# A change to a kernel

A Trainium2 kernel in raw Bass. Each change is traced through the code before it is run; then its result is given, and at the end why.

## The inputs

The reference program's inputs, by name, type and shape:

~~~text
L0_attn_x: float32 [4, 2048, 256]
L0_attn_w_qkv: float32 [768, 256]
L0_attn_w_out: float32 [256, 256]
L0_ffn_w_router: float32 [8, 256]
L0_ffn_w_gate: float32 [512, 256]
L0_ffn_w_down: float32 [8, 256, 512]
L0_c: float32 [4, 256]
L0_wmod: float32 [256, 1536]
~~~

## The kernel

This version passes the check below. Parts that the changes do not touch are left out, as marked.

~~~python
from contextlib import ExitStack
import concourse.bass as bass
from concourse import mybir
F32 = mybir.dt.float32
BF16 = mybir.dt.bfloat16
F32R = mybir.dt.float32r
I32 = mybir.dt.int32
ALU = mybir.AluOpType
ACT = mybir.ActivationFunctionType
AX_X = mybir.AxisListType.X
P = 128
D = 256
DC = D // P
# ... lines 14 to 22 left out
TILES = TOK // P
GT = 4
GROUPS = TILES // GT
GW = GT * P
# ... lines 27 to 38 left out
def adaln_block(nc, x, wqkv, wo, wr, wg, wd, c, wmod, out, xe, mod_rows):
    with ExitStack() as ctx:
# ... lines 41 to 46 left out
        X = sb("X", [P, TILES, D])
# ... lines 48 to 51 left out
        hT = sb("hT", [P, 2, DC, GW], F32R)
# ... lines 53 to 59 left out
        OTs = sb("OTs", [P, GT, P])
        An = sb("An", [P, H, DH])
        ATs = sb("ATs", [P, DC, P])
        og = sb("og", [P, D])
# ... lines 64 to 74 left out
        before = sb("before", [P, P], BF16)
# ... lines 76 to 87 left out
        st1 = sb("st1", [P, GT, 6])
        mv1 = sb("mv1", [P, GT, 2])
        vp1 = sb("vp1", [P, GT])
        rs1 = sb("rs1", [P, GT])
        nm1 = sb("nm1", [P, GT])
        nb1 = sb("nb1", [P, GT])
        st2 = sb("st2", [P, GT, 6])
        mv2 = sb("mv2", [P, GT, 2])
        vp2 = sb("vp2", [P, GT])
        rs2 = sb("rs2", [P, GT])
        nm2 = sb("nm2", [P, GT])
        nb2 = sb("nb2", [P, GT])
# ... lines 100 to 139 left out
        hT_raw = N1[:].rearrange("p t d -> p (t d)").rearrange("p (c n) -> p c n", c=DC)
# ... lines 141 to 144 left out
        hid = [[a[:, k * 1024:(k + 1) * 1024].rearrange("p (f n) -> p f n", f=FC) for k in range(2)]
               for a in (qs_flat, hT[:].rearrange("p a c n -> p (a c n)"))]
# ... lines 147 to 159 left out
        OB = ps("OB")
# ... lines 161 to 178 left out
        bn1 = sem("bn1")
        ag1 = sem("ag1")
        vpe1 = sem("vpe1")
# ... lines 182 to 189 left out
        h_raw = sem("h_raw")
        h_hi = sem("h_hi")
# ... lines 192 to 199 left out
        av_done = sem("av_done")
        ot_done = sem("ot_done")
        on_full = sem("on_full")
# ... lines 203 to 208 left out
        og_done = sem("og_done")
        x1_done = sem("x1_done")
        bn2 = sem("bn2")
        ag2 = sem("ag2")
        vpe2 = sem("vpe2")
        pow2 = sem("pow2")
        rstd2 = sem("rstd2")
# ... lines 216 to 250 left out
        def at_least(eng, s, n):
            if not (isinstance(n, int) and n <= 0):
                eng.wait_ge(s, n)
        def run_slots(eng, slot, early=None, early_at=1):
            for it in (-1, 0, 1):
                for j in range(8):
                    slot(it, j, it * 8 + j)
                    if early and it == -1 and j == early_at:
                        early()
            with eng.Fori(2, TILES // 8 - 1) as it:
                for j in range(8):
                    slot(it, j, 24 + j)
            for it in (TILES // 8 - 1, TILES // 8):
                for j in range(8):
                    slot(it, j, it * 8 + j)
            for j in range(2):
                slot(TILES // 8 + 1, j, TILES + 8 + j)
        def tile_ok(n):
            return 0 <= n < TILES
        def group_ok(n):
            return 0 <= n < GROUPS
# ... lines 272 to 276 left out
        def _(sp):
            xg = x.rearrange("(g t p) d -> g p t d", t=GT, p=P)
            sp.dma_start(X[:, 0:GT, :], xg[0]).then_inc(x_in[0], 16)
            sp.dma_start(X[:, GT:2 * GT, :], xg[1]).then_inc(x_in[1], 16)
# ... lines 281 to 285 left out
            with sp.Fori(1, GROUPS // 2) as i:
                for k in range(2):
                    sp.wait_ge(x_in[k], i * 16)
                    sp.dma_start(X[:, bass.ds(i * (2 * GT) + k * GT, GT), :],
                                 x[bass.ds((i * 2 + k) * GW, GW), :].rearrange("(t p) d -> p t d", p=P)
                                 ).then_inc(x_in[k], 16)
            def leave(i, k):
                g = i * 2 + k
                sp.wait_ge(x1_done, g * GT + GT)
                sp.dma_start(out[bass.ds(g * GW, GW), :].rearrange("(t p) d -> p t d", p=P),
                             X[:, bass.ds(g * GT, GT), :]).then_inc(stored, 16)
                at_least(sp, sent[k], i * 128)
                sp.dma_start(Hrow[:, k, :, D + 4:ROW],
                             mod_rows[bass.ds(i // 2, 1), 3 * D:4 * D].unsqueeze(1).to_broadcast([P, GT, D])
# ... lines 300 to 303 left out
            with sp.Fori(1, GROUPS // 2) as i:
                for k in range(2):
                    leave(i, k)
            def load_wd(ep, k, n):
# ... lines 308 to 310 left out
                sp.dma_start(WD_raw[k].rearrange("p f n -> p (f n)"),
                             wd[bass.ds((ep * 2 + k) * P, P), :]).then_inc(wd_in[k], 16)
            sp.wait_ge(last_rows, 1)
            sp.wait_ge(h2t_done, 2 * GROUPS)
            load_wd(0, 0, 0)
            for k in range(2):
                sp.wait_ge(sent[k], 128 * (GROUPS // 2))
            sp.wait_ge(av_done, TILES)
            sp.wait_ge(route, NR * GROUPS)
            def load_rows(ep, s, n):
# ... lines 321 to 323 left out
                sp.dma_start(Xr[s % BS],
                             xe[bass.ds(S * BW, BW), :].rearrange("(a p) r -> p a r", p=P)
# ... lines 326 to 335 left out
        def _(pool):
# ... lines 337 to 376 left out
            def breather(k):
                pool.tensor_tensor(idle[:, k:k + 1], mhalf[:, 0:1], mhalf[:, 0:1], ALU.add).then_inc(breath, 1)
            def slot_(it, j, n):
                T = it * 8 + j
                G = it * 2 + j // 4
                gn, q, gp, tp = n // 4, j % 4, (j // 4) % 2, j % 2
                leaving = q < 2 and group_ok(gn - 3)
                if leaving and q == 0:
                    at_least(pool, rested, G - 3)
                    pool.wait_ge(gb_in[1 - gp], 16 * ((it - 1) if gp == 0 else it))
                    pool.wait_ge(route, NR * (G - 3) + NR)
                    pool.tensor_tensor(idle[:, 5:6], mhalf[:, 0:1], mhalf[:, 0:1], ALU.add).then_inc(rested, 1)
                    if gn - 3 == GROUPS - 1:
# ... lines 390 to 392 left out
                def modulate():
                    hp = 1 - gp
                    if gn == 1 and q == 2:
                        pool.wait_ge(mb_in, 32)
                    b = halves(it, 0 if gp == 1 else 1)
                    if gn >= 3 and q == 2:
                        pool.wait_ge(sent[hp], 128 * ((it - 1) if gp == 0 else it))
                    pool.wait_ge(n2_ready, 4 * (G - 1) + 2 * (q - 1))
                    breather(2 * q - 4)
                    for t in (2 * q - 4, 2 * q - 3):
                        pool.tensor_tensor(Hrow[:, hp, t, 0:D], N2[:, t, :],
                                           MB[:, bass.ds(b, 1), 2, :].rearrange("p a d -> p (a d)"),
                                           ALU.mult).then_inc(h2_scaled, 1)
                    pool.wait_ge(h2_scaled, 4 * (G - 1) + 2 * (q - 1))
                    breather(2 * q - 3)
                    for t in (2 * q - 4, 2 * q - 3):
                        pool.tensor_tensor(Hrow[:, hp, t, 0:D], Hrow[:, hp, t, 0:D],
                                           MB[:, bass.ds(b, 1), 1, :].rearrange("p a d -> p (a d)"),
                                           ALU.add).then_inc(h2_done, 1)
                if q == 3 and group_ok(gn - 1) and gn != GROUPS:
                    modulate()
                def send(t):
                    for k in range(2):
                        pool.indirect_dma_start(
                            xe, bass.IndirectOffsetOnAxis(sloti[:, 1 - gp, k, t:t + 1], 0), Hrow[:, 1 - gp, t, :], None,
                            bounds_check=SLOTS - 1, oob_is_err=False).then_inc(sent[1 - gp], 16)
                if leaving and gn != GROUPS:
                    send(2 * q)
                if q == 0 and group_ok(gn + 1):
                    for cidx in range(DC):
# ... lines 423 to 443 stand in the diff
                    for t in range(GT):
                        send(t)
            pool.wait_ge(consts, N_CONST)
            run_slots(pool, slot_)
            def down_lo(ep, k):
                pool.wait_ge(wd_hi, ep * 2 + k + 1)
                pool.tensor_tensor(WD[k][1], WD_raw[k], WD[k][0].bitcast(F32), ALU.subtract).then_inc(wd_lo, 1)
            def give_back(ep, s, n):
                S = ep * (2 * BS) + s
                if s % BS == 2 and not (n >= 100 and s >= BS):
                    down_lo(*((ep, 1) if s < BS else (ep + 1, 0)))
                if s % BS == 0 and n >= 1:
                    pool.wait_ge(y_sent[0], 32 * (ep * BS + (s + 1) // 2))
                    pool.wait_ge(y_sent[1], 32 * (ep * BS + s // 2))
                pool.wait_ge(breath, 4 * (GROUPS - 1) + S)
                pool.wait_ge(ys_done, 2 * S + 2)
                breather(4)
                for a in range(2):
                    pool.indirect_dma_start(
                        out, bass.IndirectOffsetOnAxis(desti[s % 2][:, a:a + 1], 0), Ys[s % 2][:, a, :], None,
                        bounds_check=TOK - 1, oob_is_err=False, compute_op=ALU.add).then_inc(y_sent[s % 2], 16)
            down_lo(0, 0)
            pool.wait_ge(stored, 16 * GROUPS)
# ... lines 467 to 476 left out
        def _(act):
# ... lines 478 to 482 left out
            act.wait_ge(consts, N_CONST)
            act.dma_start(xe[:, 0:D + 4].rearrange("(p n) r -> p n r", p=P),
                          erow[:].to_broadcast([P, SLOTS // P, D + 4])).then_inc(init_out, 16)
            act.wait_ge(c_in, 32)
            act.activation(cS[:], cT[:], ACT.Silu).then_inc(c_silu, 1)
            act.wait_ge(mod_mm, 1)
            act.activation(saca[:, 0:DC, :], MA[:, 0:DC * BATCH].rearrange("p (a b) -> p a b", a=DC),
                           ACT.Copy).then_inc(mod_ev, 1)
            act.activation(saca[:, DC:2 * DC, :],
                           MA[:, DC * BATCH:2 * DC * BATCH].rearrange("p (a b) -> p a b", a=DC),
                           ACT.Copy, bias=1.0).then_inc(mod_ev, 1)
            act.wait_ge(w_in, 64)
            act.activation(w_qkv[:, 0], w_qkv_raw, ACT.Copy).then_inc(w_hi, 1)
            def early():
                act.activation(w_g[:, 0], w_g_raw, ACT.Copy).then_inc(w_hi, 1)
            def stage1_transposed(it, G, cidx, bcol):
                N = G + 1
                act.wait_ge(pj_full, 8 * N + 2)
# ... lines 501 to 511 stand in the diff
                if n_next == 0 and m == 0:
                    act.wait_ge(gate_fix, 5)
                if n_next >= 1 or m >= 2:
                    act.wait_ge(phi_done, 4 * N + m - 1)
                if n_next >= 2:
                    act.wait_ge(av_done, 4 * (N - 1))
                dst = QT if m < 2 else KT
                act.activation(EX[:, m % 2, :], PJ[m % 2][:], ACT.Exp)
                act.activation(dst[:, npar, m % 2, :], PJ[m % 2][:], ACT.Relu).then_inc(pj_read, 1)
            def normalise(dst, t, xt, rs, nb, s_ready):
                act.activation(dst, X[:, bass.ds(xt, 1), :].rearrange("p a d -> p (a d)"), ACT.Identity,
                               scale=rs[:, t:t + 1], bias=nb[:, t:t + 1]).then_inc(s_ready, 1)
            def ln2_norm(it, G, gn, gp):
                act.wait_ge(rstd2, G)
                if gn == GROUPS:
                    act.wait_ge(h_lo, 2 * GROUPS)
                elif gn >= 2:
                    act.wait_ge(h2_scaled, 4 * (G - 1))
                for t in range(GT):
                    normalise(N1[:, t, :] if gn == GROUPS else N2[:, t, :], t, (G - 1) * GT + t, rs2, nb2, n2_ready)
# ... lines 532 to 538 left out
            def take(dst, src, s_full, G):
                act.wait_ge(s_full, G - 1)
                act.activation(dst[:], src, ACT.Copy).then_inc(taken, 1)
            def next_tile_queries(T, q, gp, tp, n):
                q1, g1 = (q + 1) % 4, (gp if q < 3 else 1 - gp)
                act.wait_ge(phi_done, (T + 1 - q1) + 4)
                if n >= 1:
                    act.wait_ge(sc_full[0], 2 * T)
                    act.wait_ge(sc_full[1], 2 * T)
                for odd in range(2):
                    act.activation(QM[:, 1 - tp, odd], QT[:, g1, :, q1 * P:(q1 + 1) * P], ACT.Copy,
                                   scale=parity[:, odd:odd + 1]).then_inc(q_masked, 1)
            def stage1_v(G, u, npar, n_next):
                N = G + 1
                act.wait_ge(pj_full, 8 * N + u + 7)
                if n_next >= 2:
                    act.wait_ge(av_done, 4 * (N - 1))
                act.activation(VA[:, npar, 2 * u:2 * u + 2, :, 0:DH],
                               PJ[u][:].rearrange("p (t h e) -> p t h e", t=2, h=H),
                               ACT.Copy).then_inc(pj_read, 1)
            def slot_(it, j, n):
                T = it * 8 + j
                G = it * 2 + j // 4
                gn, q, gp = n // 4, j % 4, (j // 4) % 2
                npar, nx = 1 - gp, n // 4 + 1
                tp = j % 2
                stage1 = group_ok(nx)
# ... lines 566 to 581 stand in the diff
                        if gn >= 3:
                            act.wait_ge(lg_full, G - 2)
                        act.activation(h2T[:, cidx, :], PJ[cidx][:], ACT.Copy).then_inc(h2t_done, 1)
                if q == 0 and gn == GROUPS + 1:
                    act.wait_ge(sent[gp], 128 * (GROUPS // 2 - 1))
                    act.activation(Hrow[:, gp, :, 0:D], N1[:], ACT.Copy).then_inc(last_rows, 1)
                if tile_ok(n):
                    act.wait_ge(knt_full, T + 1)
                    at_least(act, state_full, T - 1)
                    act.activation(Kn[:, tp, :], MA[:, 0:D], ACT.Copy).then_inc(kn_done, 1)
                if stage1:
                    if q == 0:
                        bcol = halves(it, 0) if gp == 0 else halves(it, -1)
                        if isinstance(bcol, int):
# ... lines 596 to 601 stand in the diff
                        stage1_qk(G, 2, npar, nx)
                    else:
                        stage1_v(G, 0, npar, nx)
                if tile_ok(n - 1):
# ... lines 606 to 619 stand in the diff
                    elif q == 3:
                        stage1_v(G, 1, npar, nx)
                if q == 2 and group_ok(gn - 2):
                    g = G - 2
                    act.wait_ge(route, NR * g + 8)
                    act.activation(ee[:], lp[:], ACT.Exp).then_inc(gexp, 1)
                    act.activation(e12[:, 1, :], m2[:], ACT.Exp).then_inc(gexp, 1)
            act.wait_ge(dve_setup, 2)
            act.wait_ge(mod_ev, 2)
            run_slots(act, slot_, early, 4)
            def hidden(ep, s, n):
                S = ep * (2 * BS) + s
                for hh in range(2):
                    act.wait_ge(gate_full, 2 * S + hh + 1)
                    if n >= 2:
                        act.wait_ge(hid_lo, 2 * (S - 2) + hh + 1)
                        act.wait_ge(y_full, S - 1)
                    f = slice(2 * hh, 2 * hh + 2)
                    act.activation(hid_raw[s % 2][:, f, :], SC[hh].rearrange("p (f n) -> p f n", f=2),
                                   ACT.Silu).then_inc(silu_done, 1)
                    act.wait_ge(silu_done, 2 * S + hh + 1)
                    act.activation(hid[s % 2][0][:, f, :], hid_raw[s % 2][:, f, :], ACT.Copy).then_inc(hid_hi, 1)
            def slots_hi(ep, s, n):
# ... lines 643 to 646 left out
                act.activation(XT[s % 2][:, 0].rearrange("p c n -> p (c n)"), PJ[s % 2][:],
                               ACT.Copy).then_inc(xt_hi, 1)
            def down_hi(ep, k, n):
# ... lines 650 to 652 left out
                act.activation(WD[k][0], WD_raw[k], ACT.Copy).then_inc(wd_hi, 1)
# ... lines 654 to 673 left out
        def _(dve):
            dve.memset(VA[:], 1.0).then_inc(dve_setup, 1)
            dve.wait_ge(consts, N_CONST)
            dve.tensor_reduce(parity[:, 0:1], pairmask[:], AX_X, ALU.add).then_inc(gate_fix, 1)
            dve.wait_ge(gate_fix, 1)
            dve.tensor_scalar(parity[:, 1:2], parity[:, 0:1], -1.0, 1.0, ALU.mult, ALU.add).then_inc(dve_setup, 1)
            def early():
# ... lines 681 to 684 left out
                dve.tensor_scalar(mod12[:, 2, :], SC1m[:, 0, :], 1.0, None, ALU.add)
# ... lines 686 to 690 left out
                dve.wait_ge(gate_fix, 4)
                dve.tensor_scalar(tmp, tmp, 0.25, None, ALU.max).then_inc(mb_ev, 1)
                dve.wait_ge(mb_ev, 1)
                dve.scalar_tensor_tensor(gate, sgn, -1.0, tmp, ALU.add, ALU.mult).then_inc(gate_fix, 1)
                dve.wait_ge(gate_fix, 5)
                dve.wait_ge(w_hi, 2)
                dve.tensor_tensor(w_g[:, 1], w_g_raw, w_g[:, 0].bitcast(F32), ALU.subtract).then_inc(w_lo, 1)
            SC0m, SC1m = (SC[k][0:BATCH, :].rearrange("p (k d) -> p k d", k=2) for k in range(2))
            def masked_scores(T, pair, tp, n):
                dve.wait_ge(sc_full[pair], 2 * T + 2)
                if pair == 0 and n >= 2:
                    dve.wait_ge(av_done, T - 1)
                o = Sm[:, tp].rearrange("p (c f) i -> p c (f i)", c=DC)[:, :, 4 * pair * P:(4 * pair + 4) * P]
                dve.tensor_tensor(o.rearrange("p c (k w) -> p c k w", k=2),
                                  SCW[:, 2 * pair:2 * pair + 2, :].rearrange("p k (c w) -> p c k w", c=DC),
                                  tri[:].rearrange("p k i -> p (k i)").unsqueeze(1).unsqueeze(1)
                                  .to_broadcast([P, DC, 2, 2 * P]), ALU.mult).then_inc(sm_done, 1)
            def normalise_heads(T, between):
# ... lines 709 to 715 stand in the diff
                dve.wait_ge(rden_done, T)
                at_least(dve, at_full, T - 1)
                dve.tensor_tensor(An[:], on[:, :, 0:DH], rden[:].unsqueeze(2).to_broadcast([P, H, DH]),
                                  ALU.mult).then_inc(an_done, 1)
            def state(it, T, j):
                keep_it = carry[:].rearrange("p a b -> p (a b)")[:, bass.ds(it, 1)] if j == 7 else 1.0
                dve.wait_ge(state_full, T + 1)
                dve.scalar_tensor_tensor(Sbd[:, :, 0:SW], SB[:, 0:H * SW].rearrange("p (h w) -> p h w", h=H),
                                         keep_it, headmask[:], ALU.mult, ALU.mult).then_inc(sbd_done, 1)
            def phi(G, m, npar):
                N = G + 1
                dst = (QT if m < 2 else KT)[:, npar, m % 2, :]
                dve.wait_ge(pj_read, 6 * N + m + 1)
                dve.scalar_tensor_tensor(dst, dst, 1.0, EX[:, m % 2, :], ALU.add, ALU.min).then_inc(phi_done, 1)
            def ln_tail(st, mv, vp, nm, s_ag, s_vp, count):
                for t in range(GT):
                    dve.bn_aggr(mv[:, t, :], st[:, t, :]).then_inc(s_ag, 1)
                dve.wait_ge(s_ag, 4 * count)
                dve.tensor_scalar(nm[:].unsqueeze(2), mv[:, :, 0:1], -1.0, None, ALU.mult)
                dve.tensor_scalar(vp[:].unsqueeze(2), mv[:, :, 1:2], LN_EPS, None, ALU.add).then_inc(s_vp, 1)
            def ln1_stats(it, G, gp):
# ... lines 737 to 739 left out
                for t in range(GT):
                    dve.bn_stats(st1[:, t, :], X[:, bass.ds(L * GT + t, 1), :].rearrange("p a d -> p (a d)")
                                 ).then_inc(bn1, 1)
# ... lines 743 to 747 left out
            def choose(g, k):
                if k == 0:
                    dve.wait_ge(taken, 2 * g + 1)
                else:
                    dve.wait_ge(route, NR * g + k)
                if k == 0:
                    done(dve.tensor_reduce(lmax[:], lg[:], AX_X, ALU.max))
                elif k == 1:
                    done(dve.tensor_tensor(lp[:], lg[:], wide(lmax[:]), ALU.subtract))
                elif k == 2:
                    done(dve.tensor_scalar(lp[:], lp[:], -104.0, None, ALU.max))
                elif k == 3:
                    done(dve.scalar_tensor_tensor(cand[:], lp[:], 0.0, revb, ALU.is_equal, ALU.mult))
                elif k == 4:
                    done(dve.tensor_reduce(rk[:, 0, :], cand[:], AX_X, ALU.max))
                elif k == 5:
                    done(dve.tensor_tensor(oh[:, 0], revb, wide(rk[:, 0, :]), ALU.is_equal))
                elif k == 6:
                    done(dve.scalar_tensor_tensor(lp2[:], oh[:, 0], -1.0e30, lp[:], ALU.mult, ALU.add))
                elif k == 7:
                    done(dve.tensor_reduce(m2[:], lp2[:], AX_X, ALU.max))
                elif k == 8:
                    done(dve.tensor_tensor(cand[:], lp2[:], wide(m2[:]), ALU.is_equal))
                elif k == 9:
                    done(dve.tensor_tensor(cand[:], cand[:], revb, ALU.mult))
                elif k == 10:
                    done(dve.tensor_reduce(rk[:, 1, :], cand[:], AX_X, ALU.max))
                elif k == 11:
                    done(dve.tensor_tensor(oh[:, 1], revb, wide(rk[:, 1, :]), ALU.is_equal))
                elif k == 12:
                    done(dve.tensor_tensor(mask[:], oh[:, 0], oh[:, 1], ALU.add))
            def place(it, g, pg, gn, k):
# ... lines 780 to 783 left out
                elif k <= 8:
                    dve.wait_ge(route, NR * g + before_step[k])
                if k == 0:
                    done(dve.tensor_scalar(drop[:], pos[:], float(CAP), BIG, ALU.is_ge, ALU.mult))
                    done(dve.tensor_tensor(pbase[:], pos[:], base[:].unsqueeze(1).to_broadcast([P, GT, E]), ALU.add))
                    done(dve.tensor_reduce(msum[:], mask[:].rearrange("p t e -> p e t"), AX_X, ALU.add))
                    done(dve.tensor_reduce(esum[:], ee[:], AX_X, ALU.add))
                elif k == 1:
                    done(dve.tensor_tensor(pbase[:], pbase[:], drop[:], ALU.add))
                    done(dve.reciprocal(esum[:], esum[:]))
                    done(dve.tensor_tensor(macc[:], macc[:], msum[:], ALU.add))
                elif k == 2:
# ... lines 796 to 798 left out
                elif k == 3:
                    done(dve.tensor_reduce(slot[:], pick[:], AX_X, ALU.add))
                elif k == 4:
# ... lines 802 to 805 left out
                elif k == 5:
                    done(dve.tensor_reduce(esum[:], gk[:].rearrange("p k t -> p t k"), AX_X, ALU.add))
                elif k == 6:
                    done(dve.tensor_scalar(esum[:], esum[:], 1e-6, None, ALU.add))
                elif k == 7:
                    done(dve.reciprocal(esum[:], esum[:]))
                elif k == 8:
                    row = Hrow[:, pg].rearrange("p t r -> p r t")
                    done(dve.tensor_tensor(row[:, D:D + 2, :], gk[:],
                                           esum[:].unsqueeze(1).to_broadcast([P, 2, GT]), ALU.mult))
            def place_ids(it, pg):
                row = Hrow[:, pg].rearrange("p t r -> p r t")
                dve.tensor_scalar(row[:, D + 3:D + 4, :], rk[:, 0:1, :], -1.0, float(E), ALU.mult, ALU.add)
                dve.tensor_copy(row[:, D + 2:D + 3, :], tokf[:].unsqueeze(1))
            def slot_(it, j, n):
                T = it * 8 + j
                G = it * 2 + j // 4
                gn, q, gp = n // 4, j % 4, (j // 4) % 2
                npar = 1 - gp
# ... lines 825 to 839 stand in the diff
                    dve.wait_ge(mb_in, 32)
                if tile_ok(n):
                    masked_scores(T, 0, tp, n)
                    masked_scores(T, 1, tp, n)
                if q == 3 and group_ok(gn - 2):
# ... lines 845 to 866 stand in the diff
                    dve.wait_ge(op_full, T)
                    at_least(dve, x1_done, T - 1)
                    dve.tensor_tensor(og[:], MD[:, 0:D], MB[:, bass.ds(b, 1), 0, :].rearrange("p a d -> p (a d)"),
                                      ALU.mult).then_inc(og_done, 1)
                between()
                if tile_ok(n - 2):
                    dve.wait_ge(x1_done, T - 1)
                    dve.bn_stats(st2[:, (j - 2) % 4, :], X[:, bass.ds(T - 2, 1), :].rearrange("p a d -> p (a d)")
                                 ).then_inc(bn2, 1)
                if q == 1 and gn == GROUPS:
# ... lines 877 to 899 stand in the diff
                        dve.wait_ge(n2_ready, 4 * (G - 1) + t + 1)
                        dve.tensor_tensor(row, row, MB[:, BATCH - 1, 2, :], ALU.mult).then_inc(h2_scaled, 1)
                        dve.wait_ge(h2_scaled, 4 * (G - 1) + t + 1)
                        dve.tensor_tensor(row, row, MB[:, BATCH - 1, 1, :], ALU.add).then_inc(h2_done, 1)
                while small[0] < 13:
# ... lines 905 to 911 stand in the diff
                                  XT[par][:, 0].rearrange("p c n -> p (c n)").bitcast(F32),
                                  ALU.subtract).then_inc(xt_lo, 1)
            def hidden_lo(S, par):
                for hh in range(2):
                    f = slice(2 * hh, 2 * hh + 2)
                    dve.wait_ge(hid_hi, 2 * S + hh + 1)
                    dve.tensor_tensor(hid[par][1][:, f, :], hid_raw[par][:, f, :],
                                      hid[par][0][:, f, :].bitcast(F32), ALU.subtract).then_inc(hid_lo, 1)
            def slot_meta(ep, s, n):
                S, par = ep * (2 * BS) + s, s % 2
                t = bs[par]
                first, other, wa, wb, w = (t[:, 2 * i:2 * i + 2].unsqueeze(2) for i in range(5))
                row = Xr[s % BS]
                eno = eid[:, bass.ds(ep * 2 + s // BS, 1)]
                dve.wait_ge(rows_in[s % BS], 16 * (ep * 2 + s // BS + 1))
                dve.tensor_scalar(first, row[:, :, D + 3:D + 4], eno, None, ALU.is_equal).then_inc(meta, 1)
                if n >= 2:
                    dve.wait_ge(y_sent[par], 32 * (ep * BS + s // 2))
                dve.tensor_copy(desti[par][:].unsqueeze(2), row[:, :, D + 2:D + 3]).then_inc(meta, 1)
                dve.wait_ge(meta, 5 * S + 1)
                dve.tensor_scalar(other, first, -1.0, 1.0, ALU.mult, ALU.add).then_inc(meta, 1)
# ... lines 933 to 936 left out
                dve.tensor_tensor(w, wa, wb, ALU.add).then_inc(meta, 1)
# ... lines 938 to 963 left out
        def _(pe):
# ... lines 965 to 979 left out
            def scores(T, q, gp, tp):
# ... lines 981 to 983 left out
                at_least(pe, sm_done, 2 * T)
                at_least(pe, og_done, T - 1)
                at_least(pe, at_done, T - 1)
                for cc in range(DC):
                    for r in range(4):
                        rows = slice(32 * r, 32 * r + 32)
                        last = mm(SCW[:, r, cc * 2 * P:(cc + 1) * 2 * P], KT[rows, gp, cc, q * P:(q + 1) * P],
                                  QM[rows, tp, :, cc, :], start=True, stop=True)
                        if cc == DC - 1:
                            last.then_inc(sc_full[r // 2], 1)
            def head_rows(T, n):
                pe.wait_ge(ot_done, T)
                if tile_ok(n):
                    pe.wait_ge(sm_done, 2 * T + 1)
                else:
                    pe.wait_ge(og_done, T - 1)
                for i in range(4):
                    last = pe.transpose(MD[:, i * P:(i + 1) * P], OTs[:, i, :], ident[:])
                last.then_inc(on_full, 1)
# ... lines 1003 to 1007 left out
            def from_state(T, q, gp):
                at_least(pe, ot_done, T)
                at_least(pe, sbd_done, T)
                for i in range(4):
                    mm(OB[:, i * P:(i + 1) * P], Sbd[:, 4 * i:4 * i + 4, :].rearrange("p h w -> p (h w)"),
                       QT[:, gp, i // 2, q * P:(q + 1) * P], start=(i == 0), stop=False, skip_group_check=True)
            def from_tile(T, G, q, gp, tp, part):
# ... lines 1015 to 1017 left out
                for i in (part, part + 2):
                    for a in range(4):
                        h = 4 * i + a
                        last = mm(OB[32 * a:32 * a + SW, i * P:(i + 1) * P], VA[:, gp, q, h, :], Sm[:, tp, h, :],
                                  start=False, stop=(part == 1), skip_group_check=True)
                if part == 1:
                    last.then_inc(av_done, 1)
            def add_to_state(T, q, gp, tp, j):
# ... lines 1026 to 1030 left out
                for cc in range(DC):
                    last = mm(SB[:, cc * HC * SW:(cc + 1) * HC * SW].rearrange("p (h w) -> p h w", h=HC),
                              Kn[:, tp, cc * P:(cc + 1) * P], VA[:, gp, q, cc * HC:(cc + 1) * HC, 0:SW],
                              start=False, stop=True, skip_group_check=True)
                last.then_inc(state_full, 1)
            def attention_columns(T, n):
                pe.wait_ge(an_done, T)
                if tile_ok(n):
# ... lines 1039 to 1050 left out
            def stage1_transposes(G, gn):
                N = G + 1
                pe.wait_ge(n1_ready, 4 * N + 4)
                at_least(pe, pj_read, 6 * N)
                if group_ok(gn - 2):
                    pe.wait_ge(h2t_done, 2 * (G - 2) + 2)
                for cc in range(DC):
                    for t in range(GT):
                        last = pe.transpose(PJ[cc][:, t * P:(t + 1) * P], N1[:, t, cc * P:(cc + 1) * P], ident[:])
                    last.then_inc(pj_full, 1)
            def stage1_qk(G, m):
                N = G + 1
                if isinstance(G, int) and N == 0 and m == 0:
                    pe.wait_ge(w_lo, 1)
                if m == 0:
                    pe.wait_ge(h_raw, 2 * N + 2)
                    pe.wait_ge(h_lo, 2 * N + 2)
                elif m >= 2:
                    pe.wait_ge(pj_read, 6 * N + m - 1)
                for cc in range(DC):
                    for i, (hp, wp) in enumerate(SPLIT):
                        last = mm(PJ[m % 2][:], w_qkv[:, wp, cc, m * P:(m + 1) * P], hT[:, hp, cc, :],
                                  start=(cc + i == 0), stop=(cc == DC - 1 and i == len(SPLIT) - 1))
                last.then_inc(pj_full, 1)
            def stage1_v(G, u):
                N = G + 1
                pe.wait_ge(pj_read, 6 * N + 3 + u)
                for t in range(2):
                    for cc in range(DC):
                        for i, (hp, wp) in enumerate(SPLIT):
                            last = mm(PJ[u][:, t * D:(t + 1) * D],
                                      hT[:, hp, cc, (2 * u + t) * P:(2 * u + t + 1) * P],
# ... lines 1083 to 1085 left out
            def h2_transposes(G, gn, hp):
# ... lines 1087 to 1089 left out
                if group_ok(gn):
# ... lines 1091 to 1093 left out
                for cc in range(DC):
                    for t in range(GT):
                        row = N1[:, t, :] if gn == GROUPS + 1 else Hrow[:, hp, t, 0:D]
                        last = pe.transpose(PJ[cc][:, t * P:(t + 1) * P], row[:, cc * P:(cc + 1) * P], ident[:])
                    last.then_inc(h2t_full, 1)
            def logits(G, stage1):
                if stage1:
                    pe.wait_ge(h_raw, 2 * (G + 1) + 2)
# ... lines 1102 to 1110 left out
            def positions(G, T, n):
                g = G - 2
                pe.wait_ge(route, NR * g + 13)
                if group_ok(n // 4 + 1):
                    pe.wait_ge(pj_read, 6 * (G + 1) + 4)
                all_ = pos_ps
                mm(all_, before[:], mask[:], start=True, stop=True, skip_group_check=True)
                for t in range(GT - 1):
                    mm(all_[:, t + 1:GT, :], ones[:], mask[:, t:t + 1, :].to_broadcast([P, GT - 1 - t, E]),
                       start=False, stop=True, skip_group_check=True)
                mm(all_, ones[:], macc[:].unsqueeze(1).to_broadcast([P, GT, E]), start=False, stop=True,
                   skip_group_check=True).then_inc(pos_full, 1)
            def slot_(it, j, n):
                T = it * 8 + j
                G = it * 2 + j // 4
                gn, q, gp = n // 4, j % 4, (j // 4) % 2
                tp = j % 2
                stage1 = group_ok(gn + 1)
                if tile_ok(n):
# ... lines 1130 to 1141 stand in the diff
                    elif q == 2:
                        stage1_qk(G, 2)
                    elif q == 3:
                        stage1_v(G, 0)
                if tile_ok(n - 1):
# ... lines 1147 to 1156 stand in the diff
                    from_tile(T, G, q, gp, tp, 1)
                if tile_ok(n - 1):
                    out_product(T)
                if stage1:
                    if q == 1:
                        if group_ok(gn - 2):
                            pe.wait_ge(taken, 2 * (G - 2) + 1)
                        stage1_qk(G, 1)
                    elif q == 2:
                        stage1_qk(G, 3)
                    elif q == 3:
                        if group_ok(gn - 2):
                            pe.wait_ge(taken, 2 * (G - 2) + 2)
                        stage1_v(G, 1)
                if q == 0 and group_ok(gn - 2):
                    logits(G, stage1)
            run_slots(pe, slot_)
            pe.wait_ge(route, NR * GROUPS)
# ... lines 1175 to 1253 left out
~~~

## The check

Each version is built for the chip and then run in the instruction-level simulator with its race detector on. The run must end, and the outputs must be finite and agree with the reference within bounds. A version can fail by a data race, a semaphore race, a deadlock, NaN or inf, wrong values, a read of memory that it has not written, or a refusal by the build. The simulator fills memory that was never written with NaN and refuses most reads of bytes that still belong to an earlier tile.

## Change 1, to the kernel above

~~~diff
--- before.py
+++ after.py
@@ -423,21 +423,23 @@
                         pool.wait_ge(h_hi, 2 * (G + 1) + cidx + 1)
                         pool.tensor_tensor(hT[:, 1, cidx, :], hT_raw[:, cidx, :], hT[:, 0, cidx, :].bitcast(F32),
                                            ALU.subtract).then_inc(h_lo, 1)
-                if tile_ok(n - 1):
-                    pool.wait_ge(og_done, T)
-                    xt = X[:, bass.ds(T - 1, 1), :].rearrange("p a d -> p (a d)")
-                    pool.tensor_tensor(xt, xt, og[:], ALU.add).then_inc(x1_done, 1)
-                if q == 2 and group_ok(gn - 1) and gn != GROUPS:
-                    modulate()
                 def deviations(rs, vp, nm, nb, s_vp, s_pow, s_rstd, count):
                     pool.wait_ge(s_vp, count)
                     pool.tensor_tensor(rs[:], vp[:], mhalf[:], ALU.pow).then_inc(s_pow, 1)
                     pool.wait_ge(s_pow, count)
                     pool.tensor_tensor(nb[:], nm[:], rs[:], ALU.mult).then_inc(s_rstd, 1)
-                if q == 1 and group_ok(gn + 2):
+                if q == 2 and group_ok(gn - 1) and gn != GROUPS:
+                    deviations(rs2, vp2, nm2, nb2, vpe2, pow2, rstd2, G)
+                if q == 2 and group_ok(gn + 2):
                     deviations(rs1, vp1, nm1, nb1, vpe1, pow1, rstd1, G + 3)
-                if q == 1 and group_ok(gn - 1):
+                if tile_ok(n - 1):
+                    pool.wait_ge(og_done, T)
+                    xt = X[:, bass.ds(T - 1, 1), :].rearrange("p a d -> p (a d)")
+                    pool.tensor_tensor(xt, xt, og[:], ALU.add).then_inc(x1_done, 1)
+                if q == 1 and gn == GROUPS:
                     deviations(rs2, vp2, nm2, nb2, vpe2, pow2, rstd2, G)
+                if q == 2 and group_ok(gn - 1) and gn != GROUPS:
+                    modulate()
                 if leaving and gn != GROUPS:
                     send(2 * q + 1)
                 if leaving and q == 1 and gn == GROUPS:
@@ -501,11 +503,10 @@
                 act.activation(hT_raw[:, cidx, :], PJ[cidx][:], ACT.Identity,
                                scale=saca[:, DC + cidx, bass.ds(bcol, 1)],
                                bias=saca[:, cidx, bass.ds(bcol, 1)]).then_inc(h_raw, 1)
-            def stage1_hi(G):
+            def stage1_hi(G, cidx):
                 N = G + 1
-                for cidx in range(DC):
-                    act.wait_ge(h_raw, 2 * N + cidx + 1)
-                    act.activation(hT[:, 0, cidx, :], hT_raw[:, cidx, :], ACT.Copy).then_inc(h_hi, 1)
+                act.wait_ge(h_raw, 2 * N + cidx + 1)
+                act.activation(hT[:, 0, cidx, :], hT_raw[:, cidx, :], ACT.Copy).then_inc(h_hi, 1)
             def stage1_qk(G, m, npar, n_next):
                 N = G + 1
                 act.wait_ge(pj_full, 8 * N + m + 3)
@@ -566,16 +567,12 @@
                 if q == 1 and group_ok(gn - 2):
                     act.wait_ge(lgt_full, G - 1)
                     act.activation(lgT[:], PJ[1][:, 0:P], ACT.Copy).then_inc(lgt_done, 1)
-                if tile_ok(n - 1):
-                    act.wait_ge(av_done, T)
-                    at_least(act, on_full, T - 1)
-                    act.activation(OTs[:].rearrange("p a i -> p (a i)"), OB[:], ACT.Copy).then_inc(ot_done, 1)
+                if tile_ok(n + 1) and q != 3:
+                    next_tile_queries(T, q, gp, tp, n)
                 if q == 1 and group_ok(gn - 2):
                     take(lg, lg_ps[:, :, 0:E], lg_full, G)
                 if q == 3 and group_ok(gn - 2):
                     take(pos, pos_ps, pos_full, G)
-                if tile_ok(n + 1):
-                    next_tile_queries(T, q, gp, tp, n)
                 if q == 0 and group_ok(gn - 2):
                     for cidx in range(DC):
                         act.wait_ge(h2t_full, 2 * (G - 2) + cidx + 1)
@@ -596,6 +593,7 @@
                             bcol = max(bcol, 0)
                         stage1_transposed(it, G, 0, bcol)
                         stage1_transposed(it, G, 1, bcol)
+                        stage1_hi(G, 0)
                     elif q == 1:
                         stage1_qk(G, 0, npar, nx)
                     elif q == 2:
@@ -606,14 +604,21 @@
                     act.wait_ge(at_full, T)
                     at_least(act, op_full, T - 1)
                     act.activation(ATs[:].rearrange("p c i -> p (c i)"), MA[:, 0:D], ACT.Copy).then_inc(at_done, 1)
+                if stage1 and q == 0:
+                    stage1_hi(G, 1)
+                if tile_ok(n + 1) and q == 3:
+                    next_tile_queries(T, q, gp, tp, n)
+                if tile_ok(n):
+                    act.wait_ge(av_done, T + 1)
+                    if n >= 1:
+                        act.wait_ge(on_full, T)
+                    act.activation(OTs[:].rearrange("p a i -> p (a i)"), OB[:], ACT.Copy).then_inc(ot_done, 1)
                 if q == 2 and group_ok(gn - 1):
                     ln2_norm(it, G, gn, gp)
                 if q == 3 and group_ok(gn + 2):
                     ln1_norm(G, gn + 2)
                 if stage1:
-                    if q == 0:
-                        stage1_hi(G)
-                    elif q == 1:
+                    if q == 1:
                         stage1_qk(G, 1, npar, nx)
                     elif q == 2:
                         stage1_qk(G, 3, npar, nx)
@@ -709,7 +714,7 @@
                 on = MD.rearrange("p (h w) -> p h w", h=H)
                 dve.wait_ge(on_full, T)
                 dve.tensor_scalar(den[:].unsqueeze(2), on[:, :, DH:DH + 1], DEN_EPS, None, ALU.max).then_inc(den_done, 1)
-                between(False)
+                between()
                 dve.wait_ge(den_done, T)
                 dve.reciprocal(rden[:], den[:]).then_inc(rden_done, 1)
                 between()
@@ -825,15 +830,17 @@
                 tp = j % 2
                 stage1 = group_ok(gn + 1)
                 small = [0]
-                hold = [gn == GROUPS]
-                def between(from_q1=True):
-                    if q == 1 and (not from_q1 or hold[0]):
+                hold = [q == 1 and gn == GROUPS]
+                def between():
+                    if hold[0]:
                         return
                     k = small[0]
                     small[0] += 1
                     if group_ok(gn - 2):
-                        if q == 1 and k < 13:
+                        if q == 1 and k < 8:
                             choose(G - 2, k)
+                        if q == 2 and k < 5:
+                            choose(G - 2, k + 8)
                         if q == 3 and k < 9:
                             place(it, G - 2, gp, gn, k)
                 if n == 1:
@@ -845,22 +852,22 @@
                     if gn == GROUPS + 1:
                         dve.wait_ge(last_rows, 1)
                     place_ids(it, gp)
-                between(False)
                 if tile_ok(n - 1):
                     normalise_heads(T, between)
+                if stage1 and q >= 2:
+                    phi(G, 2 * q - 3, npar)
                 between()
-                if tile_ok(n + 1):
-                    between()
-                    between()
+                if q == 2 and group_ok(gn - 1) and gn != GROUPS:
+                    ln_tail(st2, mv2, vp2, nm2, ag2, vpe2, G)
+                between()
                 if tile_ok(n):
-                    between()
-                between()
+                    state(it, T, j)
                 between()
                 if stage1 and q in (1, 2):
                     phi(G, 2 * (q - 1), npar)
-                    between()
-                if tile_ok(n):
-                    state(it, T, j)
+                between()
+                if q == 2 and group_ok(gn + 2):
+                    ln_tail(st1, mv1, vp1, nm1, ag1, vpe1, G + 3)
                 between()
                 if tile_ok(n - 1):
                     b = halves(it, 0 if j >= 1 else 1)
@@ -877,23 +884,13 @@
                     hold[0] = False
                     dve.wait_ge(bn2, 4 * G)
                     ln_tail(st2, mv2, vp2, nm2, ag2, vpe2, G)
-                between()
+                if q == 1 and group_ok(gn - 1) and gn != GROUPS:
+                    dve.wait_ge(bn2, 4 * G)
                 if q == 0:
                     if group_ok(gn + 2):
                         ln1_stats(it, G, gp)
-                if q == 1:
-                    if group_ok(gn - 1) and gn != GROUPS:
-                        dve.wait_ge(bn2, 4 * G)
-                    if group_ok(gn + 2):
-                        dve.wait_ge(bn1, 4 * (G + 3))
-                    if stage1:
-                        phi(G, 1, npar)
-                    if group_ok(gn + 2):
-                        ln_tail(st1, mv1, vp1, nm1, ag1, vpe1, G + 3)
-                    if group_ok(gn - 1) and gn != GROUPS:
-                        ln_tail(st2, mv2, vp2, nm2, ag2, vpe2, G)
-                if q == 2 and stage1:
-                    phi(G, 3, npar)
+                if q == 1 and group_ok(gn + 2):
+                    dve.wait_ge(bn1, 4 * (G + 3))
                 if q == 2 and gn == GROUPS:
                     for t in range(GT):
                         row = N1[:, t, :]
@@ -905,7 +902,7 @@
                     between()
                 if q == 0 and group_ok(gn - 3):
                     dve.tensor_scalar(tokf[:], tokf[:], float(GW), None, ALU.add).then_inc(dve_setup, 1)
-            run_slots(dve, slot_, early)
+            run_slots(dve, slot_, early, 2)
             def slots_lo(S, par):
                 dve.wait_ge(xt_hi, S + 1)
                 dve.tensor_tensor(XT[par][:, 1].rearrange("p c n -> p (c n)"), PJ[par][:],
@@ -1130,12 +1127,12 @@
                     scores(T, q, gp, tp)
                 if q == 1 and group_ok(gn - 2):
                     logit_rows(G)
-                if q == 3 and group_ok(gn - 2):
-                    positions(G, T, n)
                 if q == 0 and group_ok(gn - 2):
                     h2_transposes(G, gn, gp)
                 if tile_ok(n):
                     from_state(T, q, gp)
+                if q == 3 and group_ok(gn - 2):
+                    positions(G, T, n)
                 if stage1:
                     if q == 1:
                         stage1_qk(G, 0)
@@ -1147,10 +1144,11 @@
                     head_rows(T, n)
                 if tile_ok(n):
                     key_rows(T, q, gp)
+                if stage1 and q == 0:
+                    stage1_transposes(G, gn)
+                if tile_ok(n):
                     from_tile(T, G, q, gp, tp, 0)
                     add_to_state(T, q, gp, tp, j)
-                if stage1 and q == 0:
-                    stage1_transposes(G, gn)
                 if tile_ok(n - 1):
                     attention_columns(T, n)
                 if tile_ok(n):
~~~

### Trace

1. The hunks in order.
 - Pool: the x1 add moves after the rs2 and rs1 `deviations`, which go from q 1 to q 2 (rs2 stays at q 1 for gn == GROUPS). `modulate` stays after the add.
 - ScalarE: `stage1_hi` is split by cidx (hT, hT_raw, h_hi).
 - ScalarE slot: the OTs copy from OB now serves tile T at the end of slot T instead of tile T-1 in the next slot. `next_tile_queries` moves early for q != 3 and late for q 3. The hi copies move.
 - VectorE `normalise_heads`: `between()` has no argument.
 - VectorE slot: choose is split 8 + 5 over q 1 and q 2. `phi`, `state` and `ln_tail` move.
 - VectorE: `early` runs after j = 2.
 - TensorE: `positions` goes after `from_state`, `stage1_transposes` before `from_tile`.

2. Does the new OTs copy read a finished OB? It waits `av_done, T + 1`, and tile T's part 1 makes the count T+1. Tile 0 waits 1. Tile 5 waits 6. The next writer of OB is `from_state(T+1)`, which waits `ot_done` T+1, so no TensorE write meets the ScalarE read in that bank.

3. Is OTs overwritten while being transposed? The readers of tile T-1 are in `head_rows` at slot T, ending with on_full = T. The copy waits `on_full, T` for n >= 1. For n = 0 there is no earlier reader. At n = TILES there is no copy, and `head_rows` waits ot_done = TILES, reached at n = TILES-1.

4. Does the copy wait inside its own slot close a cycle? TensorE at slot T runs head_rows (ot_done T, from the previous slot), key_rows, from_tile 0, add_to_state, attention_columns (an_done T), from_tile 1. ScalarE supplies Kn before the copy, and ATs too. VectorE supplies an_done after on_full T. None of these printed waits needs ot_done T+1. The waits inside key_rows, add_to_state and attention_columns are left out, but ScalarE still issues Kn, then ATs, before the copy. No cycle.

5. The phi order: counts must come as m = 0, 1, 2, 3. At q 1 `phi(G, 0)`; at q 2 first `phi(G, 2*q-3)` = m 1, then m 2; at q 3 m 3. Each waits pj_read 6N+m+1. m 1 is read late in q 1, m 2 early in ScalarE's q 2, m 3 late in q 2. ScalarE's m = 2 needs phi_done 4N+1 (m 0, q 1). Its m = 3 needs 4N+2, given early in VectorE's q 2. EX halves stay protected, and these waits go forward.

6. At q 3 `next_tile_queries` waits phi_done for all four of N. For n = -1 the value is 0 + 4. VectorE issues m 3 after `normalise_heads`, which needs on_full T. TensorE reaches head_rows through positions (route +13, finished in VectorE's q 2) and stage1_v 0 (pj_read 6N+3). ScalarE's own Kn, v0 and ATs precede the queries. TensorE's next scores come one slot later. Closed.

7. Could the early placement for q 0..2 read unfinished QT? phi_done (T-q)+4 = 4G+4 covers the whole current group, and QM[1-tp] has its last reader behind sc_full 2T on both pairs.

8. Layer norm 2: bn2 reaches 4G with the bn_stats of slot q 1, and `dve.wait_ge(bn2, 4 * G)` stands there. `ln_tail` is in q 2 before that slot's bn_stats rewrites st2[:, 0], so it reads the old group. Pool waits vpe2 = G in q 2, ScalarE waits rstd2 = G later in q 2. At gn == GROUPS both VectorE and Pool keep q 1. Counts agree: one tail per group.

9. Layer norm 1: bn1 wait 4(G+3) at the end of q 1, tail in q 2, deviations in q 2, `ln1_norm` in q 3. For the first group n = -8 stats, -7 wait, -6 tail and deviations, -5 norm. G+3 = 1. rs1/nb1 may be rewritten one group later only after Pool waited h_hi, which ScalarE gives after its ln1_norm reads. rs2/nb2 are behind n2_ready 4G at Pool's q 3.

10. Pool now waits vpe1 at q 2 before the x1 add. Does VectorE need that add to reach the tail? Before it stand on_full T, state_full T+1, pj_read 6N+3 and choose's route waits. The x1_done waits (T-1) come afterwards and are met by Pool's previous slot. ScalarE reaches qk2 and Kn without Pool's q 2 work. Then ScalarE's ln2_norm waits rstd2, issued by Pool before og_done. No cycle.

11. Startup: VectorE's `early` waits w_hi 2, which ScalarE gives after slot j = 4. That slot needs pj_full 2, from n1_ready at j = 3, from rstd1, from vpe1 at j = 2. With the call still at j = 1 this would be a cycle. The last argument is now 2, so the tail precedes it. ScalarE needs gate_fix 5 only at j = 5. Closed; lines 681 to 684 are left out, but the later call asks nothing new.

12. The choose split: q 1 does k 0..7, q 2 does 8..12, and each k >= 1 waits route NR*g+k. The loop `while small[0] < 13` guarantees all calls. The hold at q 1, gn == GROUPS returns without counting and is lifted before the loop. ScalarE's route +8 at q 2 is met by k = 7 in q 1. k = 0 waits taken 2g+1, from ScalarE's q 1 take, fed by TensorE's logit_rows after scores; none needs VectorE's rden. Positions wants +13 at q 3, after q 2.

13. `stage1_hi(G, 0)` and `(G, 1)`: each waits h_raw and h_hi rises in order, so Pool's per-cidx wait pairs properly. hT's old TensorE readers precede pj_full 8N+2. The second copy sits behind at_full T, which depends on an_done T and not on Pool's h_lo. `stage1_transposes` before from_tile needs n1_ready and pj_read from the previous slot, and h2t_done from ScalarE before its Kn. Closed.

14. `positions` after `from_state`: its start=True would, as the Trainium skill's PSUM page says, clear bits over its bank. The bank of pos_ps is on a left-out line. The waits `pj_read, 6 * (G + 1) + 4` and `taken` before `stage1_v(G, 1)` place it with PJ[1], not OB, so OB's open group keeps its bits.

15. MD: head_rows at slot T writes after sm_done 2T+1, which VectorE issues after og of the previous slot, so its read of MD is over. Sbd is rewritten by `state` only after state_full T+1, given after TensorE's from_state. og is rewritten after x1_done T-1.

16. No fault was found. The riskiest access is the same-slot read of OB into OTs, closed by `av_done, T + 1`, `on_full, T` and from_state's ot_done wait. The riskiest wait is the startup one, closed by `run_slots(dve, slot_, early, 2)`. What remains is the left-out waits. The forecast is a pass.

Verdict before the run: it passes the check (chance of passing: 84 in 100).

### Result

The version passed the check. It also gave the right result on a Trainium2 chip.

## Why change 1 passed

A near version deadlocked:

~~~text
DeadlockException: Deadlock detected!
simulate(): machine quiescent with 54 timeline(s) still parked — deadlock:
  core 0 I-105: parked on SemWait { wait: SyncWait { sync_type: semaphore, id: 149, ant_name: Some("x1_done"), wait_mode: sem_ge_imm, wait_value: Some(4), wait_reg: None }, receive_overhead_ns: 0 }
  core 0 I-1496: parked on SemWait { wait: SyncWait { sync_type: semaphore, id: 121, ant_name: Some("rstd1"), wait_mode: sem_ge_imm, wait_value: Some(1), wait_reg: None }, receive_overhead_ns: 8 }
[cut]
~~~

From that version to this one:

~~~diff
--- before.py
+++ after.py
@@ -903,5 +903,5 @@
                 if q == 0 and group_ok(gn - 3):
                     dve.tensor_scalar(tokf[:], tokf[:], float(GW), None, ALU.add).then_inc(dve_setup, 1)
-            run_slots(dve, slot_, early)
+            run_slots(dve, slot_, early, 2)
             def slots_lo(S, par):
                 dve.wait_ge(xt_hi, S + 1)
~~~

The place most easily broken is start-up. `ln_tail(st1, mv1, vp1, nm1, ag1, vpe1, G + 3)` and Pool's matching `deviations` moved from q 1 to q 2, so for group 0 they belong to j = 2 of it = -1. VectorE's `early` contains `dve.wait_ge(w_hi, 2)`. ScalarE gives the second w_hi in its own `early`, after j = 4.

Before j = 4, ScalarE has the q 3 `ln1_norm` at j = 3. Its body is left out, but it must use rstd1. At j = 4 it waits pj_full 2, which TensorE gives only after n1_ready 4.

With the default `early_at=1`, VectorE blocks on w_hi before issuing the j = 2 tail. vpe1 stays 0, Pool gives no rstd1, and ScalarE never reaches its own `early`. That is a cycle. The near version differs only in this argument, and its message shows a wait for rstd1 to reach 1, likely ScalarE's. The parked x1_done 4 is SP's `leave` for group 0, downstream of the stall.

`run_slots(dve, slot_, early, 2)` issues the tail first. The old kernel was safe with 1 because its tail stood in q 1, ahead of `early`. The rule comes from the code's in-order waits and the message. The new same-slot OTs copy is closed by `act.wait_ge(av_done, T + 1)` and `act.wait_ge(on_full, T)`.

The trace in hindsight. The forecast was right. Step 11 decided it: it placed the tail at j = 2 and ScalarE's second w_hi after j = 4, and named the cycle that a call at j = 1 would make, which the near run then showed. Recounted: G + 3 = 1 at n = -6, phi_done 4 at n = -1, eight choose steps in q 1 and five in q 2. Step 14 rested on inference, since the bank of `pos_ps` is not printed; steps 4 and 11 noted left-out waits. The pass shows no simulator fault there. The correct chip run is separate evidence, for the runs made.

To carry over. When a producer moves to a later slot of a software pipeline, check every one-off start-up block on the same engine that now comes before it. If that block waits on another engine for an increment that the engine gives only after it has needed the moved producer, that is a cycle; here the block moved too.
